# A change to a kernel

A Trainium2 kernel in raw Bass for eight cores. Each change is traced through the code before it is run; then its result is given, and at the end why.

## The inputs

From the reference program:

~~~python
kernel_name = 'mk_seq_postln_d1_jaxref_1024_76fb9e'
def setup_inputs(seed: int = 0):
    np.random.seed(seed)
    _w = jnp.asarray
    def _L0_attn_setup():
        import jax, jax.numpy as jnp
        import numpy as np
        N_HEADS = 16
        ROPE_BASE = 10000.0
        def _rope_tables(seq_len, d_head, dtype):
            inv_freq = 1.0 / ROPE_BASE ** (jnp.arange(0, d_head, 2, dtype=jnp.float32) / d_head)
            t = jnp.arange(seq_len, dtype=jnp.float32)
            freqs = t[:, None] * inv_freq[None, :]
            return (jnp.cos(freqs).astype(dtype), jnp.sin(freqs).astype(dtype))
        def _apply_rope(x, cos, sin):
            half = x.shape[-1] // 2
            x1, x2 = (x[..., :half], x[..., half:])
            return jnp.concatenate([x1 * cos - x2 * sin, x2 * cos + x1 * sin], axis=-1)
        key = jax.random.key(seed)
        k1, k2, k3 = jax.random.split(key, 3)
        d_model = 1024
        x = jax.random.normal(k1, (2, 2048, d_model), dtype=jnp.float32)
        w_qkv = jax.random.normal(k2, (d_model, 3 * d_model), dtype=jnp.float32) * d_model ** (-0.5)
        w_out = jax.random.normal(k3, (d_model, d_model), dtype=jnp.float32) * d_model ** (-0.5)
        return {'x': x, 'w_qkv': w_qkv, 'w_out': w_out}
    _L0_attn_in = _L0_attn_setup()
    def _L0_ffn_setup():
        import jax, jax.numpy as jnp
        import numpy as np
        HIDDEN = 1024
        INNER = 4096
        def _weight_quant(w):
            scale = 1.0 / jnp.clip(jnp.mean(jnp.abs(w)), 1e-05)
            wq = jnp.clip(jnp.round(w * scale), -1.0, 1.0) / scale
            return w + jax.lax.stop_gradient(wq - w)
        def _act_quant(x):
            scale = 127.0 / jnp.clip(jnp.max(jnp.abs(x), axis=-1, keepdims=True), 1e-05)
            xq = jnp.clip(jnp.round(x * scale), -128.0, 127.0) / scale
            return x + jax.lax.stop_gradient(xq - x)
        def _bitlinear(x, w):
            return jnp.einsum('bsi,oi->bso', _act_quant(x), _weight_quant(w))
        key = jax.random.key(seed)
        k0, k1, k2, k3 = jax.random.split(key, 4)
        x = jax.random.normal(k0, (4, 2048, HIDDEN), dtype=jnp.float32)
        w_gate = jax.random.normal(k1, (INNER, HIDDEN), dtype=jnp.float32) / np.sqrt(HIDDEN)
        w_up = jax.random.normal(k2, (INNER, HIDDEN), dtype=jnp.float32) / np.sqrt(HIDDEN)
        w_down = jax.random.normal(k3, (HIDDEN, INNER), dtype=jnp.float32) / np.sqrt(INNER)
        return {'x': x, 'w_gate': w_gate, 'w_up': w_up, 'w_down': w_down}
    _L0_ffn_in = _L0_ffn_setup()
    _d = {
        "L0_attn_x": _L0_attn_in["x"],
        "L0_attn_w_qkv": _L0_attn_in["w_qkv"],
        "L0_attn_w_out": _L0_attn_in["w_out"],
        "L0_ffn_w_gate": _L0_ffn_in["w_gate"],
        "L0_ffn_w_up": _L0_ffn_in["w_up"],
        "L0_ffn_w_down": _L0_ffn_in["w_down"],
    }
    _x0 = _d["L0_attn_x"]
    _d["L0_attn_x"] = jax.random.normal(jax.random.fold_in(jax.random.key(seed), 1), (8, 2048, 1024), dtype=_x0.dtype)
    del _x0
    return _d
~~~

## The kernel

This version passes the check below. Parts that the changes do not touch are left out, as marked.

~~~python
import contextlib
import numpy as np
import ml_dtypes
import concourse.bass as bass
import concourse.mybir as mybir
from concourse.bass_utils import run_bass_kernel_spmd
F32 = mybir.dt.float32
F16 = mybir.dt.float16
BF16 = mybir.dt.bfloat16
FP8 = mybir.dt.float8e4
AF = mybir.ActivationFunctionType
ALU = mybir.AluOpType
AXX = mybir.AxisListType.X
S = 2048
D = 1024
H = 16
DH = 64
NP = 8
INNER = 4096
NT = 16
NW = INNER * D
CSTAB = 25.0
UN = 2048
INV2PI = float(np.float32(1.0 / (2.0 * np.pi)))
TPI_HI = float(np.float32(2.0 * np.pi))
TPI_LO = float(np.float32(2.0 * np.pi - np.float64(np.float32(2.0 * np.pi))))
PI_CL = float(np.nextafter(np.float32(np.pi), np.float32(0.0)))
# ... lines 28 to 30 left out
CONST_VALS = [0.0, -CSTAB, 1e-5, RND16, -RND16]
NCST = 16
SB0 = 16512
SBEND = 229368
class Waits:
    def __init__(self, e):
        self.e = e
        self.passed = {}
    def fresh(self, s, v):
        if v <= self.passed.get(s.name, 0):
            return False
        self.passed[s.name] = v
        return True
    def wait_ge(self, s, v):
        if self.fresh(s, v):
            self.e.wait_ge(s, v)
    def on(self, ins, s, v):
        if self.fresh(s, v):
            ins.wait_op(s, v, "sem-ge")
        return ins
# ... lines 51 to 72 left out
    def at(self, table, k):
        return table.get(k, ())
NK = 4
NR = 7
NE = 5
NDIAG = 3
STEPS = [(c, j, kc) for c in range(NP) for j in range(4) for kc in range(4 * j + 3)]
NSTEP = len(STEPS)
NIT = NSTEP // 2 + 1
NFILL = 64 * (NP - 1)
NPRE = 15
def plan_phase1():
    P = Plan()
# ... lines 86 to 96 left out
    for c in range(7):
        if c + 2 < 8:
            k = next(k for k in range(len(rest)) if rest[k][0] != "B" or rest[k][2] < 16 - NK)
            seq += rest[:k] + [("qk", c + 2)]
            seq += rest[k:per]
# ... lines 102 to 104 left out
    def kept(u):
        return u[0] == "B" and u[2] >= 16 - NK
# ... lines 107 to 111 left out
    def top_up(i):
        if len(P.slot) < len(loads):
            P.slot.append(i)
            P.ord.append(uses[i])
            uses[i] += 1
            return [("load", len(P.slot) - 1)]
        return []
# ... lines 119 to 125 left out
    def put(table, k, v):
        table.setdefault(k, []).append(v)
    def after(n, fn):
        later.append((clock[0] + n, fn))
    def tick():
        clock[0] += 1
        due = [f for d, f in later if d <= clock[0]]
        later[:] = [(d, f) for d, f in later if d > clock[0]]
        for f in due:
            f()
        return clock[0]
    roped = set()
    def rope(c, w):
        def fin():
            put(P.rope, clock[0], (c, w))
            roped.add((c, w))
        def swap(half):
            put(P.swap, clock[0], (c, w, half))
            if half:
                after(11 if c else 5, fin)
        after(1 if c == 0 else 2, lambda: swap(0))
        after(1 if c == 0 else 3, lambda: swap(1))
    thr_due = []
    thr_done = set()
    def put_sp(jobs):
        for job in jobs:
            put(P.sp, clock[0], job)
    P.terns = []
    P.hold = {}
    def item():
        u = seq.pop(0)
        k = clock[0]
        if kept(u):
            L = P.load_of[("A", u[1], u[2])]
        else:
            L = taken[0]
# ... lines 162 to 165 left out
        if u[0] == "qk":
            after(2, lambda: put_sp(top_up(i)))
        elif u[0] == "A":
            if u[2] < 16 - NK or u[1] == 2:
                after(2, lambda: put_sp(top_up(i)))
            if u[2] == 15:
# ... lines 172 to 176 left out
            def store():
                put_sp([("tern", n)])
                put_sp(top_up(i))
# ... lines 180 to 198 left out
    got = 0.0
    rate = len(seq) / float(NSTEP - 52)
    early = {"tg": 0, "tu": 0, "wo": 0, "in": 0}
    nwo = [0]
    c = 0
    aoput = set()
    def last_pair():
# ... lines 206 to 216 left out
            def put_wo(q):
                put(P.wo, clock[0], q)
                nwo[0] += 1
                i = P.slot[P.load_of[("wo", q)]]
                if i < 4:
                    put_sp([("tu", i)])
            for q in range(4):
                after(1 + q, lambda q=q: put_wo(q))
        if early["wo"] and not early["in"] and nwo[0] == 4 and 4 * (NP - 1) in aoput:
# ... lines 226 to 238 left out
            after(n + 10, lambda: put(P.norm1b, clock[0], 1))
    for it in range(NIT):
        s = 2 * it
        pf0 = done_f
        pre = []
        pthr = []
        if s < NSTEP:
            c, j, kc = STEPS[s]
            if j == 0 and kc == 0:
                while not all((c, w) in roped for w in range(2)):
# ... lines 249 to 255 left out
        for q in (s - 2, s - 1):
            if 0 <= q < NSTEP and STEPS[q][2] == 4 * STEPS[q][1] + 2:
                n = 4 * STEPS[q][0] + STEPS[q][1]
                def norm(n=n):
                    put(P.norm, clock[0], n)
                    after(2, lambda: (put_sp([("ao", n)]), aoput.add(n)))
                lead = 4 if STEPS[q][0] < NP - 1 else 2
                if STEPS[q][2] == 4 * STEPS[q][1] + 2:
                    after(lead, norm)
        f0 = done_f
        thr = []
        if s < NSTEP:
            share += 5.4 if c == 0 else 3.56
            while done_f < NFILL and share >= 1:
# ... lines 270 to 301 left out
def build_program():
    nc = bass.Bass("TRN2", target_bir_lowering=False)
    d_x = nc.dram_tensor("x", [S, D], F32, kind="ExternalInput").ap()
    d_xu = nc.dram_tensor("xu", [8, 128, UN], F32, kind="ExternalInput").ap()
    d_wqk = nc.dram_tensor("wqk", [8, 128, UN], F32, kind="ExternalInput").ap()
    d_wv = nc.dram_tensor("wv", [4, 128, UN], F32, kind="ExternalInput").ap()
    d_wo = nc.dram_tensor("wo", [4, 128, UN], F32, kind="ExternalInput").ap()
    d_wg = nc.dram_tensor("wg", [16, 128, UN], F32, kind="ExternalInput").ap()
    d_wu = nc.dram_tensor("wu", [16, 128, UN], F32, kind="ExternalInput").ap()
    d_wd = nc.dram_tensor("wd", [16, 128, UN], F32, kind="ExternalInput").ap()
    d_cst = nc.dram_tensor("cst", [128, NCST], F32, kind="ExternalInput").ap()
    d_pos = nc.dram_tensor("pos", [128, 512], F32, kind="ExternalInput").ap()
    d_ones = nc.dram_tensor("ones", [128, 128], F32, kind="ExternalInput").ap()
    d_out = nc.dram_tensor("out", [S, D], F32, kind="ExternalOutput").ap()
    d_tern = [nc.dram_tensor(f"tern{m}", [128, 16 * UN], FP8, kind="Internal").ap()
              for m in range(2)]
    d_aor = nc.dram_tensor("aor", [NP, 128, S], BF16, kind="Internal").ap()
    d_hq = nc.dram_tensor("hqs", [NT, 128, INNER], F16, kind="Internal").ap()
    d_y1 = nc.dram_tensor("y1s", [NT, 128, D], F32, kind="Internal").ap()
    d_tab = nc.dram_tensor("tab", [3, 32, S], BF16, kind="Internal").ap()
    P = plan_phase1()
    es = contextlib.ExitStack()
    with es:
        def sem(name):
            return es.enter_context(nc.semaphore(name))
        def sems(name, n):
            return [sem(f"{name}{i}") for i in range(n)]
        place = {"n": 0}
        def at(name, off, shape, dt):
            place["n"] += 1
            size = int(np.prod(shape[1:])) * mybir.dt.size(dt)
            assert SB0 + off + size <= SBEND, (off, shape)
            t = nc.alloc_sbuf_tensor_at(f"{name}_{place['n']}", [shape[0], int(np.prod(shape[1:]))],
                                        dt, offset=SB0 + off)
            v = t[:]
            if len(shape) == 3:
                v = v.rearrange("p (a b) -> p a b", a=shape[1])
            if len(shape) == 4:
                v = v.rearrange("p (a b c) -> p a b c", a=shape[1], b=shape[2])
            return v
        K = 1024
        cst = at("cst", 0, [128, NCST], F32)
        ones = at("ones", 320, [128, 128], F32)
        part = at("part", 832, [128, 3, 16], F32)
        wsc = at("wsc", 1024, [128, 16], F32)
        tiny = at("tiny", 1088, [128, 64], F32)
        dsc = at("dsc", 64, [128, NT], F32)
        st2 = at("st2", 128, [128, 40], F32)
        st = at("st", 1344, [128, 180], F32)
        onesb = at("onesb", 2080, [128, 32], BF16)
        O = 2208
        o_xT = O
        o_V = o_xT + 32 * K
        o_QK = o_V + 32 * K
        o_cs = o_QK + 24 * K
        o_E = o_cs + 8 * K
        o_LR = o_E + 10 * K
        o_ao = o_LR + 8 * K
        o_wqk = o_ao + 2 * K
        o_swp = o_wqk + 8 * K
        o_pb = o_swp + 8 * K
        o_ring = o_pb + 16 * K
        xT = at("xT", o_xT, [128, 8, S], BF16)
        V = at("V", o_V, [128, NT, H * DH], BF16)
        QK = [[at("QK", o_QK + (2 * b + w) * 4 * K, [128, S], BF16) for w in range(2)] for b in range(3)]
        cosT = at("cosT", o_cs, [128, S], BF16)
        sinT = at("sinT", o_cs + 4 * K, [128, S], BF16)
        EZ = at("E", o_E, [128, 6, 1024], BF16)
        E = [EZ[:, i, :].rearrange("p (a b) -> p a b", a=2) for i in range(5)]
        Lb = [at("Lb", o_E + (12 + i) * K, [128, 256], F32) for i in range(2)]
        Rb = [at("Rb", o_E + (14 + i) * K, [128, 256], F32) for i in range(2)]
        ao = [at("ao", o_ao + i * K, [128, 512], BF16) for i in range(2)]
        wqk = [at("wqk", o_wqk + i * 4 * K, [128, 8, 256], BF16) for i in range(2)]
        swp = [at("swp", o_swp + i * 4 * K, [128, S], BF16) for i in range(2)]
        wv = at("wv", o_pb, [128, 8, 1024], BF16)
        cmp_ = [at("cmp", o_pb + i * 4 * K, [128, UN], FP8) for i in range(2)]
        f8o = [at("f8o", o_pb + 8 * K + i * 2 * K, [128, UN], FP8) for i in range(4)]
        ring = [at("ring", o_ring + i * 8 * K, [128, UN], F32) for i in range(NR)]
        tb = [at("tb", o_E + i * 2 * K, [128, 512], F32) for i in range(8)]
        tbb = [at("tbb", o_E + (16 + i) * K, [128, 512], BF16) for i in range(3)]
        TG = at("TG", o_xT, [128, 8, 4096], FP8)
        TD = at("TD", o_V, [128, 32, 1024], FP8)
        TU = at("TU", o_ring, [128, 8, 4096], FP8)
        wo = at("wo", o_wqk, [128, 8, 1024], BF16)
        h = at("h", o_QK, [128, 8, 512], F32)
        y2 = at("y2", o_QK + 16 * K, [128, 1024], F32)
        xqT = [at("xqT", o_cs + i * 2 * K, [128, 8, 128], BF16) for i in range(2)]
        sg = [at("sg", o_cs + 4 * K + i * K, [128, 512], BF16) for i in range(2)]
        hq = at("hq", o_E, [128, 8, 512], F16)
        hqT = at("hqT", o_LR, [128, 32, 128], BF16)
        y1 = [at("y1", o_pb + i * 4 * K, [128, 1024], F32) for i in range(2)]
        yr = [at("yr", o_pb + (2 + i) * 4 * K, [128, 1024], F32) for i in range(2)]
        o_tail = o_ring + 32 * K
        xt = [at("xt", o_tail + i * 8 * K, [128, 1024], F32) for i in range(2)]
        aot = [at("aot", o_tail + 4 * K + i * 8 * K, [128, 8, 128], BF16) for i in range(2)]
        xq = at("xq", o_tail + 6 * K, [128, 1024], F16)
        xraw = at("xraw", o_tail + 14 * K, [128, 8, 128], F16)
        hraw = at("hraw", o_tail + 16 * K, [128, 32, 128], F16)
        dstg = [at("dstg", o_tail + 16 * K, [128, UN], F32), at("dstg", o_LR, [128, UN], F32)]
        dcmp = [at("dcmp", o_QK + 16 * K + i * 2 * K, [128, UN], FP8) for i in range(2)]
        def banks(name, n=1):
            return es.enter_context(nc.psum_tensor(name, [128, n * 512], F32))[:]
        SCB = [banks(f"sc_{i}", 2) for i in range(2)]
        AV = [banks(f"av_{i}") for i in range(2)]
        SU = banks("su")
        PJ = banks("pj")
        SC = [b.rearrange("p (a b) -> p a b", a=2) for b in SCB]
        VB = [SCB[i // 2][:, (i % 2) * 512:(i % 2 + 1) * 512] for i in range(4)]
        G = [SCB[0][:, i * 512:(i + 1) * 512] for i in range(2)]
        U = [SCB[1][:, i * 512:(i + 1) * 512] for i in range(2)]
        OP = PJ
        def c_(i):
            return cst[:, i:i + 1]
        for i, v in enumerate(CONST_VALS):
            nc.const_aps.register(F32, v, c_(3 + i))
        s_cst = sem("cst_in")
        s_pos = sem("pos_in")
        s_one = sem("ones_in")
        s_ring = sems("ring_in", NR)
        s_rfree = sems("ring_taken", NR)
        s_arg = sem("sin_arg")
        s_sin = sem("sin_done")
        s_cos = sem("cos_done")
        s_tabw = sem("tab_out")
        s_tabr = sem("tab_back")
        s_init = sem("pool_init")
        s_v = sem("v_group")
        s_vc = sem("v_copied")
        s_pj = sem("proj_group")
        s_qk = sem("proj_copied")
        s_sw = sems("swap_in", 2)
        s_rope = sem("roped")
        s_sc = sem("scored")
        s_exp = sem("exped")
        s_mask = sem("masked")
        s_at = sem("attended")
        s_ln = sem("sums_read")
        s_rb = sem("inverse")
        s_ao = sem("ao_ready")
        s_aost = sems("ao_stored", 2)
        s_tern = sem("tern_unit")
        s_ts = sems("tern_stored", 4)
        s_psum = sem("abs_total")
        s_mn = sem("mean_mm")
        s_me = sem("mean_read")
        s_thr = sem("threshold")
        s_dch = sem("dve_step")
        s_ach = sem("act_step")
        s_wo = sem("wo_cast")
        s_w = sems("w_in", 8)
        s_aoin = sems("aot_in", 2)
        s_xin = sems("xt_in", 2)
        s_op = sem("op_done")
        s_opr = sem("op_read")
        s_st1 = sem("stats1")
        s_rs1 = sem("rstd1")
        s_y1 = sem("y1_ready")
        s_x1 = sem("xscale_ready")
        s_y1st = sems("y1_stored", 2)
        s_xq = sem("xq_ready")
        s_xr = sem("x_turned")
        s_xT = sem("xqT_ready")
        s_g = sem("gate_chunk")
        s_sg = sem("silu_done")
        s_u = sem("up_chunk")
        s_h = sem("h_chunk")
        s_gs = sem("gscale_ready")
        s_hs = sem("hscale_ready")
# ... lines 470 to 484 left out
        NV = 32
        LASTAT = NSTEP
        gmean, umean, dmean = wsc[:, 2:3], wsc[:, 6:7], wsc[:, 10:11]
        def ring_full(L):
            return s_ring[P.slot[L]], 16 * (P.ord[L] + 1)
        def ring_used(L):
            return s_rfree[P.slot[L]], P.ord[L] + 1
        def L_x(nb, hf):
            return P.load_of[("x", 2 * nb + hf)]
        def parts_of(s):
            c, j, kc = STEPS[s]
            if kc == 4 * j + 2:
                return [(kc, 256, 0), (kc + 1, 384, 256)]
            lo = max(0, kc - 4 * j) * 128
            return [(kc, lo, lo)]
        diag = [s for s in range(NSTEP) if STEPS[s][2] >= 4 * STEPS[s][1]]
        diag_no = {s: i + 1 for i, s in enumerate(diag)}
        def is_last(q):
            return STEPS[q][2] == 4 * STEPS[q][1] + 2
        def block_of(q):
            return 4 * STEPS[q][0] + STEPS[q][1]
        block_end = {block_of(q): q for q in range(NSTEP) if is_last(q)}
        def group_of(p):
            if p < 8:
                return 0, 1 - p % 2, p // 2, p % 2
            q = p - 8
            return 1 + q // 8, 1 - q % 8 // 4, q % 4, 0
        def p_rope(c, w):
            return 8 * c + (7 - w if c == 0 else 7 - 4 * w)
        def col(t, i):
            k = (t % 5) * 36 + i
            return st[:, k:k + 1]
        def cols(t, i, n):
            k = (t % 5) * 36 + i
            return st[:, k:k + n]
        def cols2(t, i, n):
            k = (t % 2) * 20 + i
            return st2[:, k:k + n]
        def half(ap, hf):
            return ap[:, hf * 512:(hf + 1) * 512]
        LAGD = 4
        block = es.enter_context(nc.Block())
        @block.tensor
        def _(e):
            sy = Waits(e)
            def proj_mm(c, w, nb, bank, kc, a, z):
                return e.matmul(bank[a:z, :], wqk[c % 2][:, kc, w * 128 + a:w * 128 + z],
                                xT[:, kc, nb * 512:(nb + 1) * 512], start=(kc == 0), stop=(kc == 7))
            def proj_first(p):
                c, w, nb, b = group_of(p)
                sy.wait_ge(*ring_used(P.load_of[("qk", c)]))
                sy.wait_ge(*ring_used(L_x(nb, 0)))
                sy.wait_ge(*ring_used(L_x(nb, 1)))
                if p == 8:
                    sy.wait_ge(s_qk, 7)
                elif p > 8:
                    sy.wait_ge(s_qk, p)
                elif p >= 2:
                    sy.wait_ge(s_qk, p - 1)
            for g in range(NV):
                if g in (0, 8, 16):
                    for p in {0: (0, 1), 8: (2, 3), 16: (4, 5, 6, 7)}[g]:
                        c, w, nb, b = group_of(p)
                        proj_first(p)
                        for kc in range(8):
                            ins = proj_mm(c, w, nb, (PJ, SU)[b], kc, 0, 128)
                        ins.then_inc(s_pj, 1)
                nb, hf, tq = g // 8, g % 8 // 4, 4 * (g // 8) + g % 4
# ... lines 553 to 562 left out
            def scores(s):
                c, j, kc = STEPS[s]
                Q, Kt = QK[c % 3]
                sy.wait_ge(s_rope, 2 * c + 2)
                if s < 2:
                    sy.wait_ge(s_vc, 30 + 2 * s)
                else:
                    sy.wait_ge(s_exp, s - 1)
                for k, lo, a in parts_of(s):
                    for hh in range(2):
                        p0 = hh * 64
                        ins = e.matmul(SC[s % 2][:, hh, a:a + 512 - lo],
                                       Kt[p0:p0 + 64, k * 128:(k + 1) * 128],
                                       Q[p0:p0 + 64, j * 512 + lo:(j + 1) * 512], start=True, stop=True)
                ins.then_inc(s_sc, 1)
            def attend(q, what):
                c, j, kc = STEPS[q]
                n = block_of(q)
                if what == 0:
                    if q in diag_no:
                        sy.wait_ge(s_mask, diag_no[q])
                    else:
                        sy.wait_ge(s_exp, q + 1)
                    for k, _lo, _a in parts_of(q):
                        sy.wait_ge(s_vc, 8 * (k // 4) + 4 * (c // 4) + k % 4 + 1)
                    sy.wait_ge(s_init, 2)
                    if kc == 0 and n >= 2:
                        sy.wait_ge(s_ao, n - 1)
                elif kc == 0:
                    if n == 0:
                        sy.wait_ge(s_qk, 8)
                    else:
                        sy.wait_ge(s_ln, n)
                for k, lo, at_ in parts_of(q):
                    for d in (range(2) if what == 0 else (0,)):
                        for par in range(2):
                            bs = [b for b in (par, par + 2) if b * 128 >= lo]
                            for hh in range(2 if bs else 0):
                                r = 32 * (2 * par + hh)
                                out = (AV[n % 2][r:r + 32, d * 256:(d + 1) * 256] if what == 0
                                       else SU[r:r + 32, 0:256])
                                src = E[q % NE][:, hh, :]
                                if len(bs) == 2:
                                    out = out.rearrange("p (b i) -> p b i", b=2)
                                    src = src.rearrange("p (b o i) -> p b o i", b=2, o=2)[:, :, par, :]
                                else:
                                    out = out[:, 128 * (bs[0] // 2):128 * (bs[0] // 2) + 128]
                                    a = bs[0] * 128 - lo + at_
                                    src = src[:, a:a + 128]
                                if k == 0 and what == 0 and d == 0:
                                    z = q % NE
                                    out = AV[n % 2][r:r + 32, :].rearrange("p (d b i) -> p d b i", d=2, b=2)
                                    src = EZ[:, z:6:5 - z, hh * 512:(hh + 1) * 512].rearrange(
                                        "p d (b o i) -> p d b o i", b=2, o=2)[:, :, :, par, :]
                                v = (2 * c + hh) * 64 + d * 32
                                lhs = (V[:, k, v:v + 32], onesb)[what]
                                end = k == 4 * j + 2 + par and (d == 1 or what == 1)
                                ins = e.matmul(out, lhs, src, start=k == 0 and d == 0, stop=end)
                if what == 1:
                    ins.then_inc(s_at, 1)
            def fill(f):
                p, kc = 8 + f // 8, f % 8
                c, w, nb, b = group_of(p)
                if kc == 0:
                    proj_first(p)
                    sy.wait_ge(s_me, means[0])
                proj_mm(c, w, nb, PJ, kc, 0, 64)
                ins = proj_mm(c, w, nb, PJ, kc, 64, 128)
                if kc == 7:
                    ins.then_inc(s_pj, 1)
            def outproj(t, hf, cs):
                if cs[0] == 0:
                    sy.wait_ge(s_aoin[t % 2], 32 * (t // 2 + 1))
                    sy.wait_ge(s_wo, 4)
                    if t or hf:
                        sy.wait_ge(s_opr, 2 * t + hf)
                    else:
                        sy.wait_ge(s_qk, 64)
                        sy.wait_ge(s_me, 3)
                for c in cs:
                    ins = e.matmul(OP, aot[t % 2][:, c, :], wo[:, c, hf * 512:(hf + 1) * 512],
                                   start=(c == 0), stop=(c == 7))
                if cs[-1] == 7:
                    ins.then_inc(s_op, 1)
            means = [0]
            late = []
            for it in range(NIT):
                for f in range(*P.pre_fill[it]):
                    fill(f)
                s = 2 * it
                if s < NSTEP:
                    scores(s)
                    scores(s + 1)
                qs = [q for q in (s - 2, s - 1) if 0 <= q < NSTEP]
                masked = any(q in diag_no for q in qs)
                if masked:
                    for f in range(*P.fill[it]):
                        fill(f)
                for q in qs:
                    attend(q, 0)
                for q in late + qs:
                    if q != qs[-1] or STEPS[q][2]:
                        attend(q, 1)
                late = [q for q in qs[-1:] if STEPS[q][2] == 0]
                if not masked:
                    for f in range(*P.fill[it]):
                        fill(f)
                for m in P.thr[it]:
                    sy.wait_ge(s_psum, m + 1)
                    sy.wait_ge(s_one, 16)
                    sy.wait_ge(s_qk, 8 + P.fill[it][1] // 8)
                    e.matmul(PJ[:, 0:1], ones, tiny[:, m:m + 1], start=True, stop=True).then_inc(s_mn, 1)
                    means[0] = m + 1
                for k in P.slots[it]:
                    for t, hf, a in P.at(P.op, k):
                        outproj(t, hf, range(4 * a, 4 * a + 4))
            def gate_up(t, n):
                i = 8 * t + n
                for what in range(2):
                    bank, W = ((G, TG), (U, TU))[what]
                    sy.wait_ge(s_xT, t + 1)
                    sy.wait_ge(s_w[4 * what + n // 2], 16)
                    if i < 2:
                        sy.wait_ge(s_exp, NSTEP - 1 + what)
                    elif what == 0:
                        sy.wait_ge(s_sg, i - 1)
                    else:
                        sy.wait_ge(s_h, i - 1)
                    for kc in range(8):
                        ins = e.matmul(bank[n % 2], xqT[t % 2][:, kc, :], W[:, n, kc * 512:(kc + 1) * 512],
                                       start=(kc == 0), stop=(kc == 7))
                    ins.then_inc((s_g, s_u)[what], 1)
            def down(t, dst, last):
                order = [(kc, hf) for kc in range(32) for hf in range(2)]
                if last:
                    order = [(kc, hf) for hf in range(2) for kc in range(32)]
                for kc, hf in order:
                    if kc == 0:
                        if t == 0:
                            sy.wait_ge(s_ao, 32)
                        elif t < NT - LAGD:
                            sy.wait_ge(s_ev, 2 * (t - 1) + hf + 1)
                        elif t == NT - LAGD:
                            sy.wait_ge(s_sg, 8 * NT)
                        else:
# ... lines 708 to 714 left out
                    if kc % 8 == 7 and hf == 1:
                        ins.then_inc(s_dn, 1)
                    elif kc == 31:
                        ins.then_inc(s_dh, 1)
            for t in range(NT + LAGD):
# ... lines 720 to 732 left out
        def _(e):
# ... lines 734 to 736 left out
            on(e.activation(tbb[0], tb[7], AF.Sin), s_arg, 1).then_inc(s_sin, 1)
            e.activation(tbb[1], tb[7], AF.Sin, scale=-1.0).then_inc(s_sin, 1)
            e.activation(tb[1], tb[7], AF.Sin, scale=0.5).then_inc(s_sin, 1)
            def cast(dst, L):
                on(e.activation(dst, ring[P.slot[L]].rearrange("p (a b) -> p a b", a=dst.shape[1]), AF.Copy),
                   *ring_full(L)).then_inc(s_rfree[P.slot[L]], 1)
# ... lines 743 to 746 left out
            def proj_copy(p):
                c, w, nb, b = group_of(p)
                if c >= 3:
                    sy.wait_ge(s_sc, 36 * (c - 2))
                on(e.activation(QK[c % 3][w][:, nb * 512:(nb + 1) * 512], (PJ, SU)[b], AF.Copy),
                   s_pj, p + 1).then_inc(s_qk, 1)
            for g in range(NV):
                if g in (0, 8, 16):
                    for p in {0: (0, 1), 8: (2, 3), 16: (4, 5, 6, 7)}[g]:
                        proj_copy(p)
                hf, tq = g % 8 // 4, 4 * (g // 8) + g % 4
                on(e.activation(V[:, tq, hf * 512:(hf + 1) * 512], VB[g % 4], AF.Copy),
                   s_v, g + 1).then_inc(s_vc, 1)
            def rstd_early(t):
                step[0] += 1
                on(e.activation(col(t, 14), col(t, 13), AF.Ln, bias=1e-5), s_st1, t + 1).then_inc(s_ach, 1)
                on(e.activation(col(t, 15), col(t, 14), AF.Exp, scale=-0.5), s_ach, step[0]).then_inc(s_rs1, 1)
            def xquant(t):
                if t == 0:
                    sy.wait_ge(s_wo, 4)
                else:
                    sy.wait_ge(s_xr, 16 * t)
                on(e.activation(xq, y1[t % 2], AF.Identity, bias=RND16, scale=col(t, 18)),
                   s_x1, t + 1).then_inc(s_xq, 1)
            for it in range(NIT):
                for f in range(*P.pre_fill[it]):
                    if f % 8 == 7:
                        proj_copy(8 + f // 8)
                for s in (2 * it, 2 * it + 1):
                    if s >= NSTEP:
                        continue
                    if s == 0:
                        sy.wait_ge(s_tabw, 192)
                    ps = parts_of(s)
                    a, z = ps[0][2], ps[-1][2] + 512 - ps[-1][1]
                    on(e.activation(E[s % NE][:, :, a:z], SC[s % 2][:, :, a:z], AF.Exp, bias=-CSTAB, scale=0.125),
                       s_sc, s + 1).then_inc(s_exp, 1)
                for q in (2 * it - 2, 2 * it - 1):
                    if 0 <= q < NSTEP and is_last(q):
                        n = block_of(q)
                        on(e.activation(Lb[n % 2], SU[:, 0:256], AF.Ln), s_at, q + 1).then_inc(s_ln, 1)
                        if n >= 2:
                            sy.wait_ge(s_ao, n - 1)
                        on(e.activation(Rb[n % 2], Lb[n % 2], AF.Exp, scale=-1.0), s_ln, n + 1).then_inc(s_rb, 1)
                for f in range(*P.fill[it]):
                    if f % 8 == 7:
                        proj_copy(8 + f // 8)
                for k in P.slots[it] + (P.tail if it == NIT - 1 else []):
                    for t in P.at(P.norm1a, k):
                        rstd_early(t)
                    for t in P.at(P.norm1b, k):
                        xquant(t)
            def silu(t, n):
                i = 8 * t + n
                sy.wait_ge(s_gs, t + 1)
                if i >= 2:
                    sy.wait_ge(s_h, i - 1)
                on(e.activation(sg[n % 2], G[n % 2], AF.Silu, scale=col(t, 19)), s_g, i + 1).then_inc(s_sg, 1)
            def hquant(t, gs):
                for g in gs:
                    for n in (2 * g, 2 * g + 1):
                        sy.wait_ge(s_hs, t + 1)
                        if t:
                            sy.wait_ge(s_hst[g], 16 * t)
                        e.activation(hq[:, n, :], h[:, n, :], AF.Identity, bias=RND16,
                                     scale=col(t, 32)).then_inc(s_hq, 1)
            def root1(t):
                on(e.activation(col(t, 14), col(t, 13), AF.Sqrt, bias=1e-5), s_st1, t + 1).then_inc(s_rs1, 1)
            def root2(t):
                on(e.activation(cols2(t, 14, 1), cols2(t, 13, 1), AF.Sqrt, bias=1e-5),
                   s_st2, t + 1).then_inc(s_rt2, 1)
            for t in range(NT + LAGD):
                td = t - LAGD
                if t < NT:
# ... lines 821 to 837 left out
        def _(e):
# ... lines 839 to 841 left out
            def link(ins):
                ch[0] += 1
                return ins.then_inc(s_dch, 1)
            def chained(ins):
                return on(ins, s_dch, ch[0])
# ... lines 847 to 857 left out
            def cast(dst, L):
                on(e.tensor_copy(dst, ring[P.slot[L]].rearrange("p (a b) -> p a b", a=dst.shape[1])),
                   *ring_full(L)).then_inc(s_rfree[P.slot[L]], 1)
# ... lines 861 to 892 left out
                if x >= 2:
                    sy.wait_ge(s_tern, x - 1)
                on(e.tensor_scalar(cmp_[x % 2], ring[i], wsc[:, m * 4:m * 4 + 1], F8_STEP, ALU.mult, ALU.min,
                                   saturate=False), *ring_full(L)).then_inc(s_rfree[i], 1)
                if x >= 4:
                    sy.wait_ge(s_ts[x % 4], 16 * (x // 4))
                on(e.tensor_scalar(f8o[x % 4], cmp_[x % 2], -F8_STEP, 1.0 / F8_STEP, ALU.max, ALU.mult,
                                   saturate=False), *ring_used(L)).then_inc(s_tern, 1)
            def threshold(m):
                on(e.tensor_reduce(tiny[:, m:m + 1], part[:, m, :], AXX, ALU.add), *lastsum[m]).then_inc(s_psum, 1)
                on(e.tensor_scalar(wsc[:, m * 4 + 2:m * 4 + 3], PJ[:, 0:1], 1.0 / NW, 1e-5, ALU.mult, ALU.max),
                   s_mn, m + 1).then_inc(s_me, 1)
                link(on(e.reciprocal(tiny[:, 8 + m:9 + m], wsc[:, m * 4 + 2:m * 4 + 3]), s_me, m + 1))
                chained(e.tensor_scalar(wsc[:, m * 4:m * 4 + 1], tiny[:, 8 + m:9 + m], F8_STEP, None,
                                        ALU.mult)).then_inc(s_thr, 1)
            def rope(c, w):
                X, W = QK[c % 3][w], swp[w]
                sy.wait_ge(s_tabr, 128)
                on(e.tensor_tensor(W, W, sinT, ALU.mult), s_sw[w], 64 * (c + 1))
                link(e.tensor_tensor(X, X, cosT, ALU.mult))
                chained(e.tensor_tensor(X, X, W, ALU.add)).then_inc(s_rope, 1)
            def norm(n):
                p = n % 2
                if n < 2:
                    sy.wait_ge(s_tabw, 192)
                else:
                    sy.wait_ge(s_aost[p], 16 * (n // 2))
                on(e.tensor_tensor(ao[p].rearrange("p (d q) -> p d q", d=2),
                                   AV[p].rearrange("p (d q) -> p d q", d=2),
                                   Rb[p].unsqueeze(1).broadcast_to([128, 2, 256]), ALU.mult),
                   s_rb, n + 1).then_inc(s_ao, 1)
            def put_wo(q):
                L = P.load_of[("wo", q)]
                sy.wait_ge(s_pj, 64)
                sy.wait_ge(s_rope, 16)
                on(e.tensor_copy(wo[:, 2 * q:2 * q + 2, :], ring[P.slot[L]].rearrange("p (a b) -> p a b", a=2)),
                   *ring_full(L)).then_inc(s_wo, 1)
            def opadd(t, hf):
                y = half(y1[t % 2], hf)
                sy.wait_ge(s_xin[t % 2], 16 * (t // 2 + 1))
                if t < 2:
                    sy.wait_ge(s_tern, 32)
                else:
                    sy.wait_ge(s_y1st[t % 2], 16 * (t // 2))
                    sy.wait_ge(s_xq, t - 1)
                on(e.tensor_tensor(y, OP, half(xt[t % 2], hf), ALU.add), s_op, 2 * t + hf + 1).then_inc(s_opr, 1)
                link(on(e.bn_stats(cols(t, 6 * hf, 6), y), s_opr, 2 * t + hf + 1))
                if hf == 1:
                    chained(e.bn_aggr(cols(t, 12, 2), cols(t, 0, 12))).then_inc(s_st1, 1)
            def scale1(t):
                y = y1[t % 2]
                on(e.tensor_scalar(y, y, col(t, 12), col(t, 15), ALU.subtract, ALU.mult),
                   *((s_rs1, t + 1) if t < 2 else (s_dch, inverse_at[t]))).then_inc(s_y1, 1)
                link(on(e.tensor_reduce(col(t, 16), y, AXX, ALU.max, apply_absolute_value=True), s_y1, t + 1))
                link(chained(e.tensor_scalar(col(t, 17), col(t, 16), 1e-5, 1.0 / 127.0, ALU.max, ALU.mult)))
                chained(e.reciprocal(col(t, 18), col(t, 17))).then_inc(s_x1, 1)
                e.tensor_tensor(col(t, 19), col(t, 17), gmean, ALU.mult)
                e.tensor_tensor(col(t, 20), col(t, 17), umean, ALU.mult).then_inc(s_gs, 1)
            def rstd(t):
                link(on(e.reciprocal(col(t, 15), col(t, 14)), s_rs1, t + 1))
                inverse_at[t] = ch[0]
            def xconv(t):
                if t >= 2:
                    sy.wait_ge(s_u, 8 * (t - 1))
                on(e.tensor_scalar(xqT[t % 2].rearrange("p a b -> p (a b)"), xraw.rearrange("p a b -> p (a b)"),
                                   -RND16, None, ALU.add), s_xr, 16 * (t + 1)).then_inc(s_xT, 1)
            def run_slot(k):
                for c, w in P.at(P.rope, k):
                    rope(c, w)
                for n in P.at(P.norm, k):
                    norm(n)
                for q in P.at(P.wo, k):
                    put_wo(q)
                for t, hf, a in P.at(P.op, k):
                    if a == 1:
                        opadd(t, hf)
                for t in P.at(P.norm1a, k):
                    scale1(t)
                for t in P.at(P.xconv, k):
                    xconv(t)
                for u, L in P.at(P.bg, k):
                    unit(u, L)
            for k in range(1, NV + 1):
                run_slot(k)
            for it in range(NIT):
                for m in P.thr[it]:
                    threshold(m)
                for k in P.slots[it]:
                    run_slot(k)
            for k in P.tail:
                run_slot(k)
            def dunit(i, first):
                k = i % 2
                if first:
                    if i >= 2:
                        sy.wait_ge(s_td, i - 1)
                    on(e.tensor_scalar(dcmp[k], dstg[k], wsc[:, 8:9], F8_STEP, ALU.mult, ALU.min, saturate=False),
                       s_ds[k], 16 * (i // 2 + 1)).then_inc(s_dc, 1)
                else:
                    sy.wait_ge(s_at, NSTEP)
                    on(e.tensor_scalar(TD[:, 2 * i:2 * i + 2, :].rearrange("p a b -> p (a b)"), dcmp[k],
                                       -F8_STEP, 1.0 / F8_STEP, ALU.max, ALU.mult, saturate=False),
                       s_dc, i + 1).then_inc(s_td, 1)
            def hchunk(t, n):
                i = 8 * t + n
                sy.wait_ge(s_sg, i + 1)
                if t:
                    sy.wait_ge(s_hq, 8 * (t - 1) + n + 1)
                on(e.tensor_tensor(h[:, n, :], U[n % 2], sg[n % 2], ALU.mult), s_u, i + 1).then_inc(s_h, 1)
                link(on(e.tensor_reduce(col(t, 21 + n), h[:, n, :], AXX, ALU.max, apply_absolute_value=True),
                        s_h, i + 1))
            def hscale(t):
                link(chained(e.tensor_reduce(col(t, 29), cols(t, 21, 8), AXX, ALU.max)))
                sy.wait_ge(s_gs, t + 1)
                link(chained(e.tensor_scalar(col(t, 30), col(t, 29), col(t, 20), 1e-5, ALU.mult, ALU.max)))
                link(chained(e.reciprocal(col(t, 31), col(t, 30))))
                chained(e.tensor_scalar(col(t, 32), col(t, 31), col(t, 20), 127.0, ALU.mult,
                                        ALU.mult)).then_inc(s_hs, 1)
                link(e.tensor_scalar(dsc[:, t:t + 1], col(t, 30), dmean, 1.0 / 127.0, ALU.mult, ALU.mult))
            def hconv(t, g):
                if t:
                    sy.wait_ge(s_dn, 4 * (t - 1) + g + 1)
                on(e.tensor_scalar(hqT[:, g * 8:(g + 1) * 8, :].rearrange("p a b -> p (a b)"),
                                   hraw[:, g * 8:(g + 1) * 8, :].rearrange("p a b -> p (a b)"), -RND16, None,
                                   ALU.add), s_hr[g], 16 * (t + 1)).then_inc(s_hT, 1)
            def evac(t, src):
                sy.wait_ge(s_yr[t % 2], 16 * (t // 2 + 1))
                if t:
                    sy.wait_ge(s_ot, 32 * t)
                for hf in range(2):
                    on(e.scalar_tensor_tensor(half(y2, hf), src[hf], dsc[:, t:t + 1], half(yr[t % 2], hf),
                                              ALU.mult, ALU.add),
                       *((s_dh, t + 1) if hf == 0 else (s_dn, 4 * t + 4))).then_inc(s_ev, 1)
                    link(on(e.bn_stats(cols2(t, 6 * hf, 6), half(y2, hf)), s_ev, 2 * t + hf + 1))
                chained(e.bn_aggr(cols2(t, 12, 2), cols2(t, 0, 12))).then_inc(s_st2, 1)
            def norm2(t):
                link(on(e.reciprocal(cols2(t, 15, 1), cols2(t, 14, 1)), s_rt2, t + 1))
                for hf in range(2):
                    chained(e.tensor_scalar(half(y2, hf), half(y2, hf), cols2(t, 12, 1), cols2(t, 15, 1),
                                            ALU.subtract, ALU.mult)).then_inc(s_o, 1)
# ... lines 1033 to 1066 left out
        def _(e):
# ... lines 1068 to 1079 left out
            def swap(c, w, hh):
                sy.wait_ge(s_qk, p_rope(c, w) + 1)
                if c:
                    sy.wait_ge(s_rope, 2 * (c - 1) + 2 - w)
                for b in (2 * hh, 2 * hh + 1):
                    o = b ^ 1
                    e.dma_start(out=swp[w][b * 32:(b + 1) * 32, :],
                                in_=QK[c % 3][w][o * 32:(o + 1) * 32, :]).then_inc(s_sw[w], 16)
# ... lines 1088 to 1091 left out
            e.memset(EZ[:, 5, :], 0.0).then_inc(s_init, 1)
            for it in range(NIT):
                for s in (2 * it, 2 * it + 1):
                    if s not in diag_no:
                        continue
                    lo = parts_of(s)[0][1]
                    if is_last(s):
                        tri = E[s % NE].rearrange("p a (b q) -> p a b q", q=256)[:, :, :, 0:128]
                        pat = [[0, 2], [0, 2], [1, 128]]
# ... lines 1101 to 1103 left out
                    on(e.affine_select(tri, tri, pat, ALU.is_ge, 0.0, base=0, channel_multiplier=-1),
                       s_exp, s + 1).then_inc(s_mask, 1)
                for k in P.slots[it]:
                    for c, w, hh in P.at(P.swap, k):
                        swap(c, w, hh)
        @block.sync
        def _(e):
# ... lines 1111 to 1114 left out
            def load(L):
                i = P.slot[L]
                u = P.loads[L]
                src = {"qk": d_wqk, "x": d_xu, "v": d_wv, "wo": d_wo}.get(u[0])
                src = src[u[1]] if u[0] != "A" and u[0] != "B" else (d_wg, d_wu, d_wd)[u[1]][u[2]]
                if P.ord[L]:
                    sy.wait_ge(s_rfree[i], P.ord[L])
                e.dma_start(out=ring[i], in_=src).then_inc(s_ring[i], 16)
            def tern(x):
                m, n = P.terns[x]
                sy.wait_ge(s_tern, x + 1)
                e.dma_start(out=d_tern[m][:, n * UN:(n + 1) * UN], in_=f8o[x % 4]).then_inc(s_ts[x % 4], 16)
            def store_ao(n):
                c, j = n // 4, n % 4
                sy.wait_ge(s_ao, n + 1)
                e.dma_start(out=d_aor[c][:, j * 512:(j + 1) * 512], in_=ao[n % 2]).then_inc(s_aost[n % 2], 16)
            def load_w(m, q):
# ... lines 1132 to 1135 left out
                else:
                    L = max(x for x in range(len(P.slot)) if P.slot[x] == q)
# ... lines 1138 to 1144 left out
            def load_tile(t):
                p = t % 2
                r, q0 = 64 * (t % 2), t // 4 * 512 + t % 4 // 2 * 128
                if t < 2:
                    sy.wait_ge(s_wo, 4)
                    for i in (4, 5, 6):
                        L = max(x for x in range(len(P.slot)) if P.slot[x] == i)
# ... lines 1152 to 1164 left out
            def store_y1(t):
                sy.wait_ge(s_y1, t + 1)
                e.dma_start(out=d_y1[t], in_=y1[t % 2]).then_inc(s_y1st[t % 2], 16)
            def turn_x(t):
                sy.wait_ge(s_xq, t + 1)
                if t:
                    sy.wait_ge(s_xT, t)
                e.dma_start_transpose(out=xraw, in_=xq).then_inc(s_xr, 16)
            def run_slot(k):
                for job in P.at(P.sp, k):
                    if job[0] == "load":
                        load(job[1])
                    elif job[0] == "tern":
                        tern(job[1])
                    elif job[0] == "ao":
                        store_ao(job[1])
                    elif job[0] == "tg":
                        load_w(0, job[1])
                    elif job[0] == "tu":
                        load_w(1, job[1])
                    elif job[0] == "tile":
                        load_tile(job[1])
                for t, hf, a in P.at(P.op, k):
                    if (hf, a) == (1, 1):
                        load_tile(t + 2)
                for t in P.at(P.norm1a, k):
                    store_y1(t)
                for t in P.at(P.norm1b, k):
                    turn_x(t)
            for _kind, L in P.sp_pro:
                load(L)
            for k in range(1, NV + 1):
                run_slot(k)
            for it in range(NIT):
                for k in P.slots[it]:
                    run_slot(k)
            for k in P.tail:
                run_slot(k)
            def dload(i):
                if i >= 2:
                    sy.wait_ge(s_dc, i - 1)
                elif i == 1:
                    sy.wait_ge(s_ao, 32)
                else:
                    sy.wait_ge(s_wo, 4)
                e.dma_start(out=dstg[i % 2], in_=d_wd[i]).then_inc(s_ds[i % 2], 16)
            def store_hq(t, g):
                sy.wait_ge(s_hq, 8 * t + 2 * g + 2)
                e.dma_start(out=d_hq[t][:, g * 1024:(g + 1) * 1024],
                            in_=hq[:, 2 * g:2 * g + 2, :].rearrange("p a b -> p (a b)")).then_inc(s_hst[g], 16)
            def turn_h(t, g):
                sy.wait_ge(s_hst[g], 16 * (t + 1))
                if t:
                    sy.wait_ge(s_hT, 4 * (t - 1) + g + 1)
                else:
                    sy.wait_ge(s_dc, 15)
                e.dma_start_transpose(out=hraw[:, g * 8:(g + 1) * 8, :],
                                      in_=d_hq[t][:, g * 1024:(g + 1) * 1024]).then_inc(s_hr[g], 16)
            def load_yr(t):
                sy.wait_ge(s_y1st[t % 2], 16 * (t // 2 + 1))
                if t >= 2:
                    sy.wait_ge(s_ev, 2 * (t - 2) + 2)
                e.dma_start(out=yr[t % 2], in_=d_y1[t]).then_inc(s_yr[t % 2], 16)
            def store_out(t):
                for hf in range(2):
                    sy.wait_ge(s_o, 2 * t + hf + 1)
                    e.dma_start(out=d_out[t * 128:(t + 1) * 128, hf * 512:(hf + 1) * 512],
                                in_=half(y2, hf)).then_inc(s_ot, 16)
# ... lines 1233 to 1271 left out
def _units(w, cols):
    kk, nn = w.shape
    per = UN // cols
    a = w.reshape(kk // 128 // per, per, 128, nn // cols, cols)
    a = a.transpose(3, 0, 2, 1, 4).reshape(-1, 128, UN)
    return np.ascontiguousarray(a)
def kernel(L0_attn_x, L0_attn_w_qkv, L0_attn_w_out, L0_ffn_w_gate, L0_ffn_w_up,
# ... lines 1279 to 1295 left out
    fr = np.tile(if64, 4)
# ... lines 1297 to 1316 left out
~~~

## The check

Each version is built for the chip and then run in the instruction-level simulator with its race detector on. The run must end, and the outputs must be finite and agree with the reference within bounds. A version can fail by a data race, a semaphore race, a deadlock, NaN or inf, wrong values, a read of memory that it has not written, or a refusal by the build. The simulator fills memory that was never written with NaN and refuses most reads of bytes that still belong to an earlier tile. The race detector takes semaphore waits and drains, with what follows from them, as order. Queue order serves between TensorE's matmuls and transposes, except in the row-tile case below; on another engine it does not order a compute instruction's write after an earlier compute instruction's read, whatever the distance. It also counts as data races, when nothing orders them, two engines on one PSUM bank and 32-partition quadrant, reads included; two matmuls from different row tiles of one tiling mode into one bank and quadrant; and two Pool instructions in which different Q7 cores both read or both write the same 16 partitions, the cores being counted from each operand's start partition. A wait on an engine's compute instruction covers its earlier compute instructions. Most reads of SBUF or PSUM bytes last written under another tensor's name are refused, padding included.

## Change 1, to the kernel above

~~~diff
--- before.py
+++ after.py
@@ -368,7 +368,6 @@
         sinT = at("sinT", o_cs + 4 * K, [128, S], BF16)
         EZ = at("E", o_E, [128, 6, 1024], BF16)
         E = [EZ[:, i, :].rearrange("p (a b) -> p a b", a=2) for i in range(5)]
-        Lb = [at("Lb", o_E + (12 + i) * K, [128, 256], F32) for i in range(2)]
         Rb = [at("Rb", o_E + (14 + i) * K, [128, 256], F32) for i in range(2)]
         ao = [at("ao", o_ao + i * K, [128, 512], BF16) for i in range(2)]
         wqk = [at("wqk", o_wqk + i * 4 * K, [128, 8, 256], BF16) for i in range(2)]
@@ -405,6 +404,7 @@
         AV = [banks(f"av_{i}") for i in range(2)]
         SU = banks("su")
         PJ = banks("pj")
+        SUH = [SU[:, i * 256:(i + 1) * 256] for i in range(2)]
         SC = [b.rearrange("p (a b) -> p a b", a=2) for b in SCB]
         VB = [SCB[i // 2][:, (i % 2) * 512:(i % 2 + 1) * 512] for i in range(4)]
         G = [SCB[0][:, i * 512:(i + 1) * 512] for i in range(2)]
@@ -435,8 +435,7 @@
         s_exp = sem("exped")
         s_mask = sem("masked")
         s_at = sem("attended")
-        s_ln = sem("sums_read")
-        s_rb = sem("inverse")
+        s_ln = sem("inverse")
         s_ao = sem("ao_ready")
         s_aost = sems("ao_stored", 2)
         s_tern = sem("tern_unit")
@@ -591,8 +590,8 @@
                 elif kc == 0:
                     if n == 0:
                         sy.wait_ge(s_qk, 8)
-                    else:
-                        sy.wait_ge(s_ln, n)
+                    elif n >= 2:
+                        sy.wait_ge(s_ln, n - 1)
                 for k, lo, at_ in parts_of(q):
                     for d in (range(2) if what == 0 else (0,)):
                         for par in range(2):
@@ -600,7 +599,7 @@
                             for hh in range(2 if bs else 0):
                                 r = 32 * (2 * par + hh)
                                 out = (AV[n % 2][r:r + 32, d * 256:(d + 1) * 256] if what == 0
-                                       else SU[r:r + 32, 0:256])
+                                       else SUH[n % 2][r:r + 32, :])
                                 src = E[q % NE][:, hh, :]
                                 if len(bs) == 2:
                                     out = out.rearrange("p (b i) -> p b i", b=2)
@@ -645,7 +644,6 @@
                 if cs[-1] == 7:
                     ins.then_inc(s_op, 1)
             means = [0]
-            late = []
             for it in range(NIT):
                 for f in range(*P.pre_fill[it]):
                     fill(f)
@@ -660,10 +658,8 @@
                         fill(f)
                 for q in qs:
                     attend(q, 0)
-                for q in late + qs:
-                    if q != qs[-1] or STEPS[q][2]:
-                        attend(q, 1)
-                late = [q for q in qs[-1:] if STEPS[q][2] == 0]
+                for q in qs:
+                    attend(q, 1)
                 if not masked:
                     for f in range(*P.fill[it]):
                         fill(f)
@@ -781,13 +777,6 @@
                     a, z = ps[0][2], ps[-1][2] + 512 - ps[-1][1]
                     on(e.activation(E[s % NE][:, :, a:z], SC[s % 2][:, :, a:z], AF.Exp, bias=-CSTAB, scale=0.125),
                        s_sc, s + 1).then_inc(s_exp, 1)
-                for q in (2 * it - 2, 2 * it - 1):
-                    if 0 <= q < NSTEP and is_last(q):
-                        n = block_of(q)
-                        on(e.activation(Lb[n % 2], SU[:, 0:256], AF.Ln), s_at, q + 1).then_inc(s_ln, 1)
-                        if n >= 2:
-                            sy.wait_ge(s_ao, n - 1)
-                        on(e.activation(Rb[n % 2], Lb[n % 2], AF.Exp, scale=-1.0), s_ln, n + 1).then_inc(s_rb, 1)
                 for f in range(*P.fill[it]):
                     if f % 8 == 7:
                         proj_copy(8 + f // 8)
@@ -920,7 +909,11 @@
                 on(e.tensor_tensor(ao[p].rearrange("p (d q) -> p d q", d=2),
                                    AV[p].rearrange("p (d q) -> p d q", d=2),
                                    Rb[p].unsqueeze(1).broadcast_to([128, 2, 256]), ALU.mult),
-                   s_rb, n + 1).then_inc(s_ao, 1)
+                   s_ln, n + 1).then_inc(s_ao, 1)
+            def inverse(n):
+                if n >= 2:
+                    sy.wait_ge(s_ao, n - 1)
+                on(e.reciprocal(Rb[n % 2], SUH[n % 2]), s_at, block_end[n] + 1).then_inc(s_ln, 1)
             def put_wo(q):
                 L = P.load_of[("wo", q)]
                 sy.wait_ge(s_pj, 64)
@@ -979,6 +972,9 @@
                     threshold(m)
                 for k in P.slots[it]:
                     run_slot(k)
+                for q in (2 * it - 2, 2 * it - 1):
+                    if 0 <= q < NSTEP and is_last(q):
+                        inverse(block_of(q))
             for k in P.tail:
                 run_slot(k)
             def dunit(i, first):
~~~

### Trace

1. The hunks in order.
   - `Lb` is dropped; SBUF at `o_E` + 12..14 K loses that name.
   - `SUH` is added: two [128, 256] fp32 halves of `SU`, which is one 512-column bank.
   - `s_rb` goes; `s_ln` is kept under the label "inverse".
   - In `attend`, the sums wait changes from `s_ln >= n` for n >= 1 to `s_ln >= n - 1` for n >= 2.
   - The sums output moves from `SU[r:r + 32, 0:256]` to `SUH[n % 2][r:r + 32, :]`.
   - `late` goes, so the sums of both steps are issued in their own iteration.
   - ScalarE loses Ln and Exp, with their `s_at`, `s_ao` and `s_ln` waits.
   - `norm` waits `s_ln >= n + 1` in place of `s_rb`.
   - VectorE gains `inverse(n)`: a reciprocal from `SUH[n % 2]` to `Rb[n % 2]`, incrementing `s_ln`.
   - VectorE calls `inverse` after the slots of each iteration.

2. Space and names. Nothing grows: `SUH` consists of views and `Lb` is removed. The PSUM total stays at 2·2 + 2 + 1 + 1 = 8 banks. The printed uses of `Lb` and `s_rb` are all removed or changed. `block_end` is defined before the engine bodies; `block_end[0]` is 2, `block_end[1]` is 9, `block_end[31]` is 287.

3. Is the new operand legal? `e.reciprocal(Rb[n % 2], SUH[n % 2])` reads fp32 PSUM and writes fp32 SBUF with 128 partitions and 256 columns on each side. VectorE has one tensor input here, and it may read PSUM. The shapes match.

4. Is `Rb` safely written by another engine? `Rb[0]` lies at `o_E` + 14 K, over `tb[7]`, which ScalarE's Sin instructions read. `inverse(0)` waits `s_at >= 3`, which follows the attends, which follow exp, and ScalarE's first exp waits `s_tabw >= 192` after those Sin instructions. For n >= 2, `sy.wait_ge(s_ao, n - 1)` puts `norm(n - 2)` before the overwrite. All 256 columns are written under the name `Rb` before `norm` reads them. That access is ordered.

5. Does dropping `late` expose an `E` buffer? `E[s % NE]` with NE = 5 is rewritten by exp(s), which waits `s_sc >= s + 1`. For s = 6 (iteration 3) the buffer was used by q = 1, whose values and sums were issued in iteration 1, before scores(6) on TensorE. The wait on a TensorE instruction covers its earlier ones. Issuing the sums earlier only widens that margin.

6. Do the has_written bits survive two groups sharing a bank? The PSUM page of the Trainium skill says `first_mm` clears the bits, but not the data, of the whole bank on the written quadrants. Block n's opening matmul clears the bits of block n - 1's half. In iteration 2, qs = (2, 3): `attend(2, 1)` finishes block 0 with `end`, and only then does `attend(3, 1)` open block 1 with `start`. No accumulation of block 0 follows, and its data stays. The groups do not interleave, so the sums keep their values.

7. What orders TensorE's writes of one half against VectorE's read of the other? STEPS begins with kc = 0, 1, 2 for block 0 and kc = 0..6 for block 1. In iteration 2 TensorE issues scores(4), scores(5), `attend(2, 0)`, `attend(3, 0)`, `attend(2, 1)`, `attend(3, 1)`.
   `attend(2, 1)` ends with `ins.then_inc(s_at, 1)`, bringing `s_at` to 3. That releases `inverse(0)`, which waits `s_at >= 3` and reads `SU[:, 0:256]` on all 128 partitions.
   TensorE goes straight to `attend(3, 1)`: kc is 0 and n = 1, so neither the `n == 0` branch nor `elif n >= 2` applies. It waits for nothing and writes `SU[r:r + 32, 256:512]` for r = 0, 32, 64, 96.
   The addresses are disjoint, but bank and quadrants are the same. The PSUM page of the Trainium skill says that a TensorE write and a VectorE read of one bank and quadrant collide even on disjoint columns.

8. Could another wait cover the pair? `attend(3, 0)` precedes `attend(2, 1)` and waits on `s_exp` or `s_mask`, `s_vc` and `s_init`; none follows from `inverse(0)`, which cannot start before `s_at` = 3. The fills wait on `s_qk`, `s_me` and ring semaphores and lie outside the gap between the two attends. In the other direction, `inverse(0)` waits only for `s_at >= 3`, and `attend(3, 1)` brings `s_at` to 4. Neither access is before the other. The removed `s_ln >= n` was the ordering wait: formerly n = 1 waited `s_ln >= 1`, after the read of `SU`.

9. A middle trip and the last. For block 2 (first step 10), the new wait is `s_ln >= 1`, which covers `inverse(0)` but not `inverse(1)`, released by `s_at >= 10`. Steps 11 and 12 then write `SUH[0]` while `inverse(1)` may read `SUH[1]`. Block 31 waits `s_ln >= 30`, leaving `inverse(30)` uncovered. The overlap recurs at every block boundary.

10. Can VectorE's order deadlock? `norm(n)` waits on `s_ln`, now incremented by VectorE itself, so `inverse(n)` must come first in its program. `inverse` is called after the slots of the iteration in which the block ends, and `norm` is planned `lead` = 4 ticks later, or 2 for the last head. If an iteration held enough slots, `norm(n)` would precede `inverse(n)` and block. The lines that fill `P.slots` are left out, so this remains open. For block 0 the collision pair is met in iteration 2; a last-head stall would come far later.

11. Weighing. The values, `E` reuse, `Rb` reuse and shapes hold up. The two-half scheme separates addresses but leaves both engines in one bank, and the wait that kept them apart was relaxed by a whole block. The pair `attend(3, 1)` against `inverse(0)` is unordered on every schedule and met early, ahead of the possible deadlock. The forecast is a data race reported as a PSUM bank conflict on `SU`.

Verdict before the run: it fails with a data race (chance of passing: 4 in 100).

### Result

The version failed with a data race.

~~~text
PsumBankConflict: PSUM bank conflict (core 0): DVE READ(su) and the earlier PE WRITE(su) both use PSUM bank 6, partitions 0-31, and nothing orders them: the earlier instruction is PE instruction #445 and engine DVE is only synchronized with PE instructions through #416.
Prior Instruction I-634 :  PE Matmult out=[dt.float32@su_set+256:[[512, 32], [1, 256]]] in=[dt.bfloat16@E_20_62_set:[[6144, 128], [256, 2], [1, 128]], dt.bfloat16@onesb_9_51_set:[[32, 128], [1, 32]]] start_tensor_calc=False stop_tensor_calc=False tile_size=(128, 32) tile_position=(0, 0) 
Current Instruction I-10947 : DVE Reciprocal wait:S[attended]>=3 out=[dt.float32@Rb_21_63_set:[[256, 128], [1, 256]]] in=[dt.float32@su_set:[[512, 128], [1, 256]]]  update:S[inverse]++1
~~~

## Trying a fix

Step 7 found this fault: PE #445 writes `su` from column 256 for `attend(3, 1)`, while the Reciprocal waiting attended>=3 reads columns 0 to 255, both in bank 6. Restore `s_ln >= n` and, because `inverse` now follows VectorE slots, `late`; order each `inverse` by the norms.

~~~diff
--- before.py
+++ after.py
@@ -591,6 +591,6 @@
                     if n == 0:
                         sy.wait_ge(s_qk, 8)
-                    elif n >= 2:
-                        sy.wait_ge(s_ln, n - 1)
+                    else:
+                        sy.wait_ge(s_ln, n)
                 for k, lo, at_ in parts_of(q):
                     for d in (range(2) if what == 0 else (0,)):
@@ -645,4 +645,5 @@
                     ins.then_inc(s_op, 1)
             means = [0]
+            late = []
             for it in range(NIT):
                 for f in range(*P.pre_fill[it]):
@@ -659,6 +660,8 @@
                 for q in qs:
                     attend(q, 0)
-                for q in qs:
-                    attend(q, 1)
+                for q in late + qs:
+                    if q != qs[-1] or STEPS[q][2]:
+                        attend(q, 1)
+                late = [q for q in qs[-1:] if STEPS[q][2] == 0]
                 if not masked:
                     for f in range(*P.fill[it]):
@@ -901,5 +904,11 @@
                 link(e.tensor_tensor(X, X, cosT, ALU.mult))
                 chained(e.tensor_tensor(X, X, W, ALU.add)).then_inc(s_rope, 1)
+            due = []
+            normed = [0]
+            def flush():
+                while due and normed[0] >= due[0]:
+                    inverse(due.pop(0))
             def norm(n):
+                flush()
                 p = n % 2
                 if n < 2:
@@ -911,4 +920,6 @@
                                    Rb[p].unsqueeze(1).broadcast_to([128, 2, 256]), ALU.mult),
                    s_ln, n + 1).then_inc(s_ao, 1)
+                normed[0] += 1
+                flush()
             def inverse(n):
                 if n >= 2:
@@ -971,9 +982,10 @@
                 for m in P.thr[it]:
                     threshold(m)
+                for q in (2 * it - 2, 2 * it - 1):
+                    if 0 <= q < NSTEP and is_last(q):
+                        due.append(block_of(q))
                 for k in P.slots[it]:
                     run_slot(k)
-                for q in (2 * it - 2, 2 * it - 1):
-                    if 0 <= q < NSTEP and is_last(q):
-                        inverse(block_of(q))
+                flush()
             for k in P.tail:
                 run_slot(k)
~~~

Each opening sum now waits until the previous block's reciprocal has read `SU`, so neither half is touched by two engines together. `late` lets a threshold finish before TensorE needs that reciprocal. Holding `inverse(n)` until `norm(n - 1)` is issued, and placing it before `norm(n)`, avoids the visible cycles on VectorE. The left-out slot plan could still hide a deadlock; names, space and E reuse look safe. Chance of passing: 83 in 100.

The patched version passed the check.

The run confirms that the patched version passes, not that `late` and the `flush` order are needed: neither was tested alone, and both guard against left-out slots. It was not run on a chip. The restored wait cures the fault, giving up the overlap of reciprocal and next sums and the removal of `late`. "for `attend(3, 1)`" is false: an `E` operand at offset 0, which is `E[0]`, and `start_tensor_calc=False` fit q = 5. "Each opening sum" excludes block 0, which waits `s_qk >= 8`.

## Why change 1 failed

The deciding rule is on the Trainium skill's PSUM page: two engines in one bank and quadrant need an order, even at disjoint columns.

Before the change, `sy.wait_ge(s_ln, n)` put block n's opening sums after ScalarE's `Ln` read of block n - 1, and the later sums followed in TensorE order.

On a chip, overlapping accesses would do harm: that page says colliding reads mostly return wrong data and the run ends with status 1004.

The trace in hindsight. The forecast was right. Steps 7 and 8 decided it, and both hold.

The message reports a later matmul of block 1, from `attend(5, 1)`, rather than the `attend(3, 1)` of step 7. Both lack the same wait, so the cause is the same.

Step 10 rested on the left-out slot lines and left the `norm` before `inverse` stall open. The result does not settle it for the failing version, since the message reports only the bank conflict. In the patched version `norm(n)` calls `flush()` first, which issues a pending `inverse(n)` once `norm(n - 1)` is issued. That excludes this stall from program order.

To carry over. When a PSUM buffer is split into halves so that one engine can write while another reads, check whether both halves lie in one bank and on the same quadrants. If they do, some wait, direct or through a chain of waits, must still order the two engines' accesses.
